# A change to a kernel

A Trainium2 kernel in raw Bass. Each change is traced through the code before it is run; then its result is given, and at the end why.

## The inputs

From the reference program:

~~~python
kernel_name = 'mk_gnn_preln_d4_gnn_r8_3c9b1d'
~~~

The reference program's inputs, by name, type and shape:

~~~text
x: float32 [6250, 128]
src: int32 [100000]
dst: int32 [100000]
edge_type_2: int32 [100000]
edge_weight1: float32 [100000, 1]
L0_gnn_Wn: float32 [128, 128]
L0_gnn_bn: float32 [128]
L0_gnn_WQ: float32 [4, 128, 128]
L0_gnn_bQ: float32 [4, 128]
L0_gnn_WK: float32 [4, 128, 128]
L0_gnn_bK: float32 [4, 128]
L0_gnn_WV: float32 [4, 128, 128]
L0_gnn_bV: float32 [4, 128]
L0_gnn_WO: float32 [4, 128, 128]
L0_gnn_bO: float32 [4, 128]
L0_gnn_ln_g: float32 [4, 128]
L0_gnn_ln_b: float32 [4, 128]
L0_gnn_Wout: float32 [128, 128]
L0_gnn_bout: float32 [128]
L1_gnn_Wk: float32 [128, 128]
L1_gnn_bk: float32 [128]
L1_gnn_Wq: float32 [128, 128]
L1_gnn_bq: float32 [128]
L1_gnn_Wv: float32 [128, 128]
L1_gnn_bv: float32 [128]
L1_gnn_a_rel: float32 [2, 8, 16, 16]
L1_gnn_m_rel: float32 [2, 8, 16, 16]
L1_gnn_p_rel: float32 [2, 8]
L1_gnn_Wa: float32 [128, 128]
L1_gnn_ba: float32 [128]
L1_gnn_skip: float32 []
L2_gnn_W: float32 [256, 128]
L2_gnn_b: float32 [128]
L3_gnn_W: float32 [128, 128]
L3_gnn_b: float32 [128]
~~~

## The kernel

This version passes the check below. Parts that the changes do not touch are left out, as marked.

~~~python
from contextlib import ExitStack
import numpy as np
import concourse.bass as bass
from concourse import mybir
F32 = mybir.dt.float32
BF16 = mybir.dt.bfloat16
I32 = mybir.dt.int32
F16 = mybir.dt.float16
ALU = mybir.AluOpType
ACT = mybir.ActivationFunctionType
AX = mybir.AxisListType
RMAX = bass.bass_isa.ReduceOp.max
P = 128
# ... lines 14 to 21 left out
ECOL = NCH + 4 * CH
# ... lines 23 to 25 left out
S = 16
# ... lines 27 to 32 left out
NG = 2 * EPOCH * NEP
# ... lines 34 to 41 left out
RUNC = RUNG * S
# ... lines 43 to 47 left out
DCAP = 40
DREST = 32
DCOLS = -(-(DCAP + (DENSE - 1) * DREST) // S) * S
UNIT = 7
UNITS = T // UNIT
# ... lines 53 to 56 left out
def ds(a, n):
    return bass.ds(a, n)
# ... lines 59 to 61 left out
    def __init__(self, engine, sem, first=0):
        self.engine, self.sem, self.first, self.n = engine, sem, first, 0
# ... lines 64 to 67 left out
    def wait(self, back=0):
# ... lines 69 to 82 left out
def psum(nc, ctx, name, shape, dtype=F32):
    return ctx.enter_context(nc.psum_tensor(fresh(nc, name), shape, dtype))
# ... lines 85 to 93 left out
    k.after = buf(nc, p, "after", [P, P])
# ... lines 95 to 117 left out
def edge_layout(nc, c, k, so, src, dst, kind, weight):
# ... lines 119 to 123 left out
    with ExitStack() as s:
        m = open_stage(nc, s, ["blank", "loaded", "converted"])
        raw = {n: buf(nc, s, f"{n}_raw", [P, ECOL], I32) for n in ("src", "dst", "kind")}
# ... lines 127 to 131 left out
        with nc.Block() as block:
            @block.gpsimd
            def _(pool):
                for n in ("src", "dst", "kind"):
                    pool.memset(raw[n][:], -1).then_inc(m["blank"], 1)
# ... lines 137 to 233 left out
MAPP = NG * S // WORDS
HALF = float(2.0 ** 98)
def order_nodes(nc, k, fill, empty, pieces_d, deg, place, words_d, resets_d, sched, perm, deg_p, runs, dn):
    with ExitStack() as s:
# ... lines 238 to 271 left out
        before = buf(nc, s, "map_before", [T, WORDS], BF16)
# ... lines 273 to 287 left out
        earlier = buf(nc, s, "run_earlier", [P, P])
# ... lines 289 to 297 left out
        with nc.Block() as block:
# ... lines 299 to 310 left out
            def _(dve):
# ... lines 312 to 438 left out
                columns = tm[0:MAPP].rearrange("p (g s) -> p g s", s=S)
# ... lines 440 to 518 left out
            def _(sp):
                sp.wait_ge(m["run_filled"], 1)
                sp.dma_start(key[0:WHOLE, NCH:NCH + 1], key[1:WHOLE + 1, 0:1], allow_slow_non_contiguous=True).then_inc(m["run_next"], 16)
                sp.dma_start(key[WHOLE:P - 1, NCH:NCH + 1], key[WHOLE + 1:P, 0:1], allow_slow_non_contiguous=True).then_inc(m["run_next"], 16)
# ... lines 523 to 541 left out
def lay_runs(nc, k, runs, list_d, x_d, w_d, b_d, table_d):
    with ExitStack() as s:
# ... lines 544 to 547 left out
        loaded = [m[f"loaded{g}"] for g in range(NGT)]
# ... lines 549 to 570 left out
        with nc.Block() as block:
# ... lines 572 to 580 left out
            def _(dve):
# ... lines 582 to 603 left out
                for t in range(T):
                    column = dve.value_load(runs.column[0:1, t:t + 1], min_val=0, max_val=RUNC)
# ... lines 606 to 885 left out
NEAR = 12
# ... lines 887 to 898 left out
SC = 16
# ... lines 900 to 907 left out
SLICES = TURN_ALL + 2
# ... lines 909 to 917 left out
def list2_buffers(nc, c):
# ... lines 919 to 922 left out
    so.earlier = buf(nc, c, "sort_earlier", [P, P])
# ... lines 924 to 937 left out
    so.list_d = nc.dram_tensor("list_out_d", [LIST2, 1], F32, kind="Internal").ap()
# ... lines 939 to 1112 left out
def near_edges(nc, k, so, chunks, sweeps):
    with ExitStack() as s:
        m = open_stage(nc, s, ["own", "made", "listed", "spread", "turned", "ready", "facts", "stored"])
        listed = buf(nc, s, "near_listed", [T, 2, NEAR, P])
# ... lines 1117 to 1139 left out
        with nc.Fori(0, turns) as e:
            with nc.Block() as block:
                @block.sync
                def _(sp):
                    for r in range(2):
                        sp.dma_start(listed[:, r].rearrange("t c p -> t (c p)"), so.regions_d[r * T:(r + 1) * T, ds(e * CHUNK, NEARP)]
                                     ).then_inc(m["listed"], 16)
# ... lines 1147 to 1151 left out
                    for r in range(2):
                        for i in range(REST):
                            rest = so.regions_d[(1 + i) * ROWS2 + r * T:(1 + i) * ROWS2 + (r + 1) * T]
                            n = min(NEARP - i * FARC * P, FARC * P)
                            sp.dma_start(rest[:, ds(e * CHUNK + NEARP, n)],
                                         listed[:, r].rearrange("t c p -> t (c p)")[:, i * FARC * P:i * FARC * P + n]).then_inc(m["stored"], 16)
# ... lines 1158 to 1165 left out
                def _(dve):
                    own = Steps(dve, m["own"])
                    wide = [T, NEAR, P]
                    dve.wait_ge(m["listed"], 32)
                    own(dve.tensor_copy(whole[:], listed[:, 0]))
# ... lines 1171 to 1184 left out
                    own(dve.scalar_tensor_tensor(real, listed[:, 0], 0.0, inside[:], ALU.is_lt, ALU.is_gt))
# ... lines 1186 to 1188 left out
                    own(dve.tensor_tensor(listed[:, 0], listed[:, 0], real, ALU.mult))
# ... lines 1190 to 1198 left out
                def _(pe):
                    pe.wait_ge(m["spread"], 1)
                    for c in range(NEAR):
                        pe.transpose(facts_ps[:, 0, c, 0:T], lane[:, c, :], k.ident[0:T, 0:T])
                        mm = pe.transpose(facts_ps[:, 1, c, 0:T], listed[:, 1, c, :], k.ident[0:T, 0:T])
# ... lines 1204 to 1223 left out
def tile_pass(nc, k, mode, table_d, so, chunks, sweeps, rows_d, residual_d=None):
    weigh = mode == "weigh"
    with ExitStack() as s:
        m = open_stage(nc, s, ["own", "zeroed", "hot", "weighted", "summed", "taken", "passed", "halves",
# ... lines 1228 to 1230 left out
                       + [f"listed{g}" for g in range(NGT)] + [f"got{b}" for b in range(RB)]
                       + ["late_weighted"]
                       + [f"late{p}" for p in range(len(PARTS) - 1)])
        listed = [m[f"listed{g}"] for g in range(NGT)]
# ... lines 1235 to 1297 left out
        with nc.Fori(0, turns) as e, nc.Fori(0, again) as again_i:
            with nc.Block() as block:
                @block.sync
                def _(sp):
                    def lists(g):
                        for r in range(2):
                            sp.dma_start(packed[:, r, g * GT:(g + 1) * GT, :],
                                         so.regions_d[ds(again_i * ROWS2 + (r * T + g * GT), GT), ds(e * CHUNK + NEARP, FARC * P)]
                                         .rearrange("t (p c) -> p t c", c=FARC)).then_inc(listed[g], 16)
                    def rows_of_window(t):
                        if t >= 2:
                            sp.wait_ge(m["near_hot"], HOTS * (t - 1))
                        sp.dma_start(window[t % 2][:].rearrange("p c j -> p (c j)"),
                                     so.window_d[ds(e * T + t, 1)].rearrange("a n -> (a n)").partition_broadcast(P)
# ... lines 1312 to 1353 left out
                def _(dve):
# ... lines 1355 to 1360 left out
                    def unpack(g):
                        ts = slice(g * GT, (g + 1) * GT)
                        dve.wait_ge(listed[g], 32)
# ... lines 1364 to 1462 left out
                def _(act):
# ... lines 1464 to 1482 left out
                    for t in range(T + 4):
# ... lines 1484 to 1498 left out
                        if weigh and t < T:
                            if t % GT == 0:
                                act.wait_ge(listed[t // GT], 32)
# ... lines 1502 to 1594 left out
def edge_pass(nc, k, mode, table_d, table_rows, width, list_d, words_d, resets_d, sched, fetch=None, sort=None, room=None, dn=None):
    B = PAIRS
    R = 1 if mode == "attend" else 16
# ... lines 1598 to 1601 left out
    with ExitStack() as s:
        m = open_stage(nc, s, ["own", "listed0", "listed1", "read0", "read1", "scored", "powered", "weighted", "routed", "summed",
                               "block_summed", "sum_taken", "passed", "dve_passed", "pe_passed", "fetched", "sorted", "totals", "before",
                               "spread", "placed", "evicted", "scattered", "x_loaded0", "x_loaded1", "xt_ps", "xt", "asked", "asked_ps", "asked_t",
                               "mask0", "mask1", "dense_ps", "masked", "dense_power", "power_ps", "power_t", "dense_summed", "dense_taken"]
                       + [f"got{q}{b}" for q in range(2) for b in range(B)])
        listed, read = [m["listed0"], m["listed1"]], [m["read0"], m["read1"]]
# ... lines 1609 to 1639 left out
        nothing = buf(nc, s, "nothing", [P, W if mode == "attend" else HW], BF16)
        if mode == "attend":
# ... lines 1642 to 1645 left out
            power_t = [buf(nc, s, f"dense_power_t{h}", [P, 4, P]) for h in range(2)]
            asked = buf(nc, s, "dense_asked", [P, P])
            asked_t = buf(nc, s, "dense_asked_t", [P, P])
            least = buf(nc, s, "dense_least", [P, UNITS + 1])
            shrink = buf(nc, s, "dense_shrink", [P, UNITS])
# ... lines 1651 to 1657 stand in the diff
            total = psum(nc, s, "ps_total", [P, 2, 3, 512], F32)
        if sort is not None:
            so, layer = sort
            mine = buf(nc, s, "sort_mine", [P, 2, SC])
# ... lines 1662 to 1682 left out
        with nc.Block() as block:
            @block.vector
            def _(dve):
# ... lines 1686 to 1688 left out
                if mode == "attend":
                    for q in range(2):
                        dve.memset(rows[q][:, :, P:P + 1], 1.0)
                    dve.memset(k.x1[:, :, P:P + 1], 1.0)
                    dve.memset(least[:, 0:1], BIG)
                if sort is not None:
# ... lines 1695 to 1702 left out
        with nc.Fori(0, epochs) as e:
            pairs = nc.values_load(sched[0:1, ds(e, 1)], min_val=LEAST_PAIRS if dn is None else LEAST_DENSE, max_val=EPOCH)
            ahead = 0 if dn is None else nc.values_load(sched[0:1, NEP + 1:NEP + 2], min_val=0, max_val=2 * EPOCH)
            def turns(engine, body):
                if sort is not None:
# ... lines 1708 to 1715 left out
            with nc.Block() as block:
                @block.sync
                def _(sp):
                    def mask(i, u):
                        r = u % 2
                        sp.wait_ge(m["power_ps"], i * (2 * UNITS) + (2 if u < 2 else 2 * u))
                        sp.dma_start(masked[r][:], masks_of[ds(i, 1), :, u * UW:(u + 1) * UW].rearrange("a p c -> (a p) c")
                                     ).then_inc(loaded_masks[r], 16)
                    def body(i, sorting, d, part):
                        for q in range(2):
                            g = e * (2 * EPOCH) + (i * 2 + q)
                            if dn is not None:
# ... lines 1728 to 1730 left out
                            sp.dma_start(meta[q][:].rearrange("p s r -> p (s r)"),
                                         list_d[ds(g, 1)].rearrange("a p r -> (a p) r")).then_inc(listed[q], 16)
                            sp.dma_start(words[q][:], words_d[ds(g, 1), :]).then_inc(listed[q], 16)
                            sp.dma_start(resets[q][:, 1:S + 1], resets_d[ds(g, 1), :].rearrange("a s -> (a s)").partition_broadcast(P)
                                         ).then_inc(listed[q], 16)
                            if d is not None:
# ... lines 1737 to 1742 stand in the diff
                        for q in range(2):
                            pool.wait_ge(listed[q], i * 48 + 48)
                            if mode == "attend":
                                pool.wait_ge(m["weighted"], (i * 2 + (q + 1)) * WG)
                                pool.sem_inc(m["passed"], 1)
                            for j in range(S):
                                if mode == "heads" and j % HS == 0:
                                    pool.wait_ge(m["weighted"], (i * 2 + q) * WG + (j // HS + 1))
                                    pool.sem_inc(m["passed"], 1)
# ... lines 1752 to 1758 stand in the diff
                                                            ).then_inc(m["scattered"], 16)
                    if sort is not None:
                        pool.dma_start(so.list_d[0:P], so.lane[:]).then_inc(m["scattered"], 16)
                    turns(pool, body)
                    if sort is not None:
                        pool.wait_ge(m["scattered"], 16 * TURNS + 16)
                @block.tensor
                def _(pe):
# ... lines 1767 to 1777 left out
                    if sort is not None:
# ... lines 1779 to 1790 left out
                        pe.matmul(count_ps, totals[:].rearrange("p r t -> p (r t)"), so.one_bf[:], start=True, stop=True,
                                  skip_group_check=True).then_inc(m["placed"], 1)
                    def load_words(i, q):
                        pe.wait_ge(listed[q], i * 48 + 48)
# ... lines 1795 to 1804 stand in the diff
                                    pe.wait_ge(m["routed"], (i * 2 + q) * B + (j // 2 + 1))
                                else:
                                    pe.wait_ge(m["weighted"], (i * 2 + (q + 2)) * B + (j // 2 + 1))
                            part = pe.snap(within(step_of(loaded, j), 2))
                            mm = pe.matmul(total[:, q, ds(part, 1), 0:W].rearrange("p a w -> p (a w)"), k.ident[:], wide[:, j % WS, :],
                                           start=False, stop=True, skip_group_check=True)
                            if mode == "heads" and j % 2 == 1:
                                mm.then_inc(m["block_summed"], 1)
                        if mode == "attend" and columns[-1] == S - 1:
                            mm.then_inc(m["summed"], 1)
                    def turn_queries(i):
                        pe.wait_ge(m["asked"], i + 1)
                        pe.wait_ge(m["power_t"], i * (2 * UNITS) + 1)
                        pe.transpose(power_ps[:, 0:P], asked[:], k.ident[:]).then_inc(m["asked_ps"], 1)
                        pe.wait_ge(m["asked_t"], i + 1)
                    def scores(i, u):
                        pe.wait_ge(m["masked"], i * UNITS + (u + 1))
                        t0 = u * UNIT
                        pe.matmul(dense_ps[:, 0, :].rearrange("p (t c) -> p t c", c=P), asked_t[:], xt[:, t0:t0 + 4, :],
                                  start=True, stop=True)
                        pe.matmul(dense_ps[:, 1, 0:UW - 512].rearrange("p (t c) -> p t c", c=P), asked_t[:], xt[:, t0 + 4:t0 + UNIT, :],
                                  start=True, stop=True).then_inc(m["dense_ps"], 1)
                    def turn_powers(i, u, h):
                        if h == 0:
                            pe.wait_ge(m["dense_power"], i * UNITS + (u + 1))
                        pe.wait_ge(m["power_t"], i * (2 * UNITS) + (2 * u + h + 1))
                        for j in range((4, UNIT - 4)[h]):
                            c = 4 * h + j
                            mm = pe.transpose(power_ps[:, j * P:(j + 1) * P], masked[u % 2][:, c * P:(c + 1) * P], k.ident[:])
                        mm.then_inc(m["power_ps"], 1)
# ... lines 1835 to 1844 stand in the diff
                        if d is not None:
                            for u in UNITS_OF[part]:
                                if u not in (4, UNITS - 1):
                                    scores(d, u + 1)
                                turn_powers(d, u, 0)
                                if u not in (0, 4):
                                    dense_sums(d, u - 1, 1)
                                turn_powers(d, u, 1)
# ... lines 1853 to 1862 stand in the diff
                            else:
                                add_columns(i, 0, loaded, range(S // 2, S))
                                turn_queries(d + 1)
                                scores(d + 1, 0)
                            place(i)
                            add_columns(i, 1, load_words(i, 1), range(S))
                            return
                        for q in range(2):
                            if sorting:
                                (count_earlier, place)[q](i)
                            add_columns(i, q, load_words(i, q), range(S))
                    if mode == "attend":
                        for n in range(XGROUPS):
# ... lines 1876 to 1879 left out
                            for t in range(4 * n, min(4 * n + 4, T)):
                                mm = pe.transpose(dense_ps[:, n % 2, (t - 4 * n) * P:(t - 4 * n + 1) * P], k.x1[:, t, 0:P], k.ident[:])
                            mm.then_inc(m["xt_ps"], 1)
                        pe.wait_ge(m["xt"], XGROUPS)
                        turn_queries(0)
                        scores(0, 0)
                    turns(pe, body)
# ... lines 1887 to 1897 stand in the diff
                    def weigh_columns(i, q, columns):
                        if columns[0] == 0:
                            act.wait_ge(m["powered"], i * 2 + (q + 1))
                            act.wait_ge(m["summed"], i * 2 + (q + 2))
                        for j in columns:
                            ins = act.activation(wide[:, j, :], rows[q][:, j, :], ACT.Copy, scale=power[q][:, 0, j + 1:j + 2])
                            if j % 2 == 1:
                                ins.then_inc(m["weighted"], 1)
                    def dense_powers(i, u):
                        act.wait_ge(m["masked"], i * UNITS + (u + 2))
                        act.activation(shrink[:, u:u + 1], least[:, u:u + 1], ACT.Exp, bias=least[:, u + 1:u + 2], scale=-1.0)
                        act.activation(masked[u % 2][:], masked[u % 2][:], ACT.Exp, bias=least[:, u + 1:u + 2], scale=-1.0
                                       ).then_inc(m["dense_power"], 1)
# ... lines 1911 to 1913 left out
                    def powers_over(i, u, h):
                        act.wait_ge(m["power_ps"], i * (2 * UNITS) + (2 * u + h + 3))
                        act.wait_ge(m["dense_summed"], i * (2 * UNITS) + (2 * u + h + 1))
                        n = (4, UNIT - 4)[h]
                        act.copy(power_t[h][:, 0:n, :], power_ps[:, 0:n * P].rearrange("p (t c) -> p t c", c=P)).then_inc(m["power_t"], 1)
                    def body(i, sorting, d, part):
                        if d is not None:
                            if part == 0:
# ... lines 1922 to 1934 stand in the diff
                                weigh_columns(i, 0, range(S // 2, S))
                                queries_over(d + 1)
                            powers(i, 1)
                            weigh_columns(i, 1, range(S))
                            return
                        for q in range(2):
                            powers(i, q)
                            if mode == "attend":
                                weigh_columns(i, q, range(S))
# ... lines 1944 to 1964 left out
                def _(dve):
# ... lines 1966 to 1990 left out
                    if mode == "attend":
                        dve.sem_inc(m["masked"], 1)
                        dve.sem_inc(m["power_ps"], 2)
                        dve.sem_inc(m["power_t"], 1)
                        dve.sem_inc(m["dense_summed"], 2)
                        dve.sem_inc(m["dense_taken"], 1)
                    def mask_scores(i, u):
                        dve.wait_ge(m["dense_ps"], i * UNITS + (u + 1))
                        dve.wait_ge(loaded_masks[u % 2], i * (16 * len(range(u % 2, UNITS, 2))) + 16 * (u // 2 + 1))
                        dve.wait_ge(m["masked"], i * UNITS + (u + 1))
                        dve.sem_inc(m["dve_passed"], 1)
                        dve.tensor_tensor_reduce(masked[u % 2][:], dense_ps[:].rearrange("p b c -> p (b c)")[:, 0:UW], masked[u % 2][:],
                                                 1.0, least[:, u:u + 1], ALU.add, ALU.min, least[:, u + 1:u + 2]).then_inc(m["masked"], 1)
                    def add_dense(i, u):
                        dve.wait_ge(m["dense_summed"], i * (2 * UNITS) + (2 * u + 4))
# ... lines 2006 to 2014 stand in the diff
                        dve.wait_ge(m["dense_taken"], i * UNITS + (UNITS + 1))
                        dve.sem_inc(m["dve_passed"], 1)
                        dve.tensor_tensor(k.acc[:, ds(place, 1), 0:W].rearrange("p a w -> p (a w)"), dense[:],
                                          dn.there[:, ds(i, 1)].to_broadcast([P, W]), ALU.mult)
                    def ask(i):
                        tile = k.q[:, ds(i, 1), 0:P] if i is not None else k.q[:, 0:1, 0:P]
# ... lines 2021 to 2023 left out
                    def dense_step(d, part, q, j):
                        if (part, q, j) == ASK_AT:
                            ask(d + 1)
                        for u in range(UNITS):
                            if MASK_AT[u] == (part, q, j):
                                mask_scores(d, u)
                            if TAKE_AT[u] == (part, q, j):
# ... lines 2031 to 2033 left out
                    def sort_step(own, i, turn, column, step):
                        if step == 0:
                            own(dve.tensor_tensor(mine[:, 1], so.facts[:, 0, ds(column, SC)], so.sign[:, ds(turn, 1)].to_broadcast([P, SC]), ALU.mult))
# ... lines 2037 to 2039 left out
                            own(dve.scalar_tensor_tensor(mine[:, 1], so.hi[:, ds(column, SC)], 1.0, mine[:, 0], ALU.add, ALU.mult))
# ... lines 2041 to 2054 left out
                        if step == 4:
                            own(dve.tensor_copy(facts_ps, so.facts[:, :, ds(column, SC)]))
# ... lines 2057 to 2084 left out
                    def body(i, sorting, d, part):
                        for q in range(2):
                            own = Steps(dve, m["own"], i * (2 * PER + 1) + q * PER)
                            if d is not None:
# ... lines 2089 to 2091 left out
                            dve.wait_ge(listed[q], i * 48 + 48)
# ... lines 2093 to 2095 left out
                            if q == 0:
                                late = first_tile(dve.value_load(late_word[0:1, 0:1], min_val=0, max_val=64 * 4 ** PAIRS - 1))
                                if sorting:
                                    turn = layer * (TURNS - 1) + i
                                    column = dve.value_load(so.slice[0:1, ds(turn, 1)], min_val=0, max_val=SLICES) * SC
# ... lines 2101 to 2104 left out
                            for j in range(S):
# ... lines 2106 to 2116 left out
                                if sorting and j % 2 == 1:
                                    sort_step(sown, i, turn, column, q * B + j // 2)
                                if d is not None:
# ... lines 2120 to 2148 left out
                            if d is not None:
# ... lines 2150 to 2156 left out
                            if d is not None:
# ... lines 2158 to 2173 left out
                        assert not sorting or sown.n == SORT_STEPS, sown.n
# ... lines 2175 to 2184 left out
            if fetch is not None:
                nc.sync.wait_ge(m["fetched"], 16 * FETCHED[fetch[2]])
            close_stage(nc, m)
XGROUPS = -(-T // 4)
UNITS_OF = ((0, 1, 2, 3), (4, 5, 6))
MASKS_OF = (((0, 1), (2, 3)), ((4, 5), (6,)))
MASK_AT = ((0, 0, -1), (0, 0, 8), (0, 0, 13), (0, 1, 3), (0, 1, 11), (1, 0, 4), (1, 0, 12))
TAKE_AT = ((0, 0, 14), (0, 1, 4), (0, 1, 12), (1, 0, 3), (1, 0, 13), (1, 1, 2), (1, 1, 10))
ASK_AT = (1, 1, 5)
GT = 7
NGT = T // GT
EPS = 1e-5
def scatter_rows(pool, k, m, done, rows, table_d):
    for t in range(T):
        if t % GT == 0:
# ... lines 2200 to 2210 left out
def split_bias(dve, m, row, parts, rest, first=0):
    own = Steps(dve, m["split"], first)
    own(dve.tensor_copy(parts[:, 0, :], row))
    own.wait()
    own(dve.tensor_tensor(rest[:], row, parts[:, 0, :], ALU.subtract))
# ... lines 2216 to 2222 left out
def linear(nc, k, prepare, weights, finish, bias, width=P, names=(), per_prepare=0, per_finish=0, extra=None,
# ... lines 2224 to 2227 left out
    with ExitStack() as s:
# ... lines 2229 to 2244 left out
        with nc.Block() as block:
            @block.vector
            def _(dve):
                own = Steps(dve, m["own"])
                def first_half(g):
                    if take is not None:
# ... lines 2251 to 2256 left out
                def second_half(g):
                    if take is None:
# ... lines 2259 to 2261 left out
                    if take is None and not early_taken:
# ... lines 2263 to 2308 left out
            def _(act):
# ... lines 2310 to 2314 left out
                if act_extra is not None:
                    act_extra(act, m, b, 0)
                turned(0)
                with act.Fori(0, NGT - 1) as g:
                    if act_extra is not None:
                        act_extra(act, m, b, g + 1)
                    turned(g + 1)
                    if late_act is not None:
                        late_act(act, m, b, g)
                if late_act is not None:
                    late_act(act, m, b, NGT - 1)
            if extra is not None:
# ... lines 2327 to 2329 left out
            if sp_extra is not None:
# ... lines 2331 to 2334 left out
def tl(array, g, w=None):
    return array[:, ds(g * GT, GT), :] if w is None else array[:, ds(g * GT, GT), 0:w]
# ... lines 2337 to 2368 left out
def row(v, l=None):
    return v.rearrange("(a n) -> a n", a=1)
GB = 4
FETCHED = {False: 9, True: 7}
NGB = -(-T // GB)
# ... lines 2374 to 2397 stand in the diff
    W2 = P if last else P + 1
    with ExitStack() as s:
        m = open_stage(nc, s, ["own", "shares", "raw_ps", "raw", "made_ps", "made", "spread_ps", "weighed", "turned_ps", "turned",
                               "summed_ps", "stat", "rooted", "scale", "normed", "stored", "rows_ps", "rows", "out_ps", "out_taken",
                               "scattered", "marked", "unmarked"] + [f"kept{g}" for g in range(NGB if last else 0)])
# ... lines 2403 to 2423 left out
        sum_ps = [psum(nc, s, f"lt_sum{r}", [P, GB, P], F32) for r in range(2)]
        rows_ps = psum(nc, s, "lt_rows", [P, GB, P], F32)
        next_ps = rows_ps
        out_ps = psum(nc, s, "lt_out", [P, GB, P if last else 256], F32)
        w2 = k.w1 if last else wz
        with nc.Block() as block:
            @block.sync
            def _(sp):
                sp.wait_ge(m["unmarked"], 2)
                of_group = k.marks_d[:, 0:(NGB - 1) * GB * P].rearrange("r (g j p) -> r j g p", j=GB, p=P)
                for j in range(GB):
                    sp.dma_start(k.marks[32 * j:32 * j + 2, 0:NGB - 1, :], of_group[:, j]).then_inc(m["marked"], 16)
                    sp.dma_start(add4[32 * j + 1:32 * j + 2, j, :], I["L0_gnn_bO"][ds(l, 1)]).then_inc(m["marked"], 16)
                sp.dma_start(k.marks[0:2, NGB - 1, :], k.marks_d[:, (NGB - 1) * GB * P:NPAD]).then_inc(m["marked"], 16)
            @block.tensor
            def _(pe):
                for r, n in enumerate(made):
                    pe.transpose(w_ps[:, r, :], k.raw[n][:], k.ident[:])
                pe.matmul(w_ps[0:BROWS, 3, :], k.bv[:].to_broadcast([P, BROWS]), k.raw["WO"][:], start=True, stop=True).then_inc(m["raw_ps"], 1)
                pe.wait_ge(m["raw"], 1)
                pe.matmul(made_ps[:, 0, :], wt["WV"][:, 0:P], k.raw["WO"][:], start=True, stop=True).then_inc(m["made_ps"], 1)
                def next_weights():
                    if not last:
                        pe.wait_ge(m["raw"], 4)
                        both = next_ps[:].rearrange("p a b -> p (a b)")
                        pe.matmul(both[:, 0:P + 1], wt["WQ"][:, 0:P], wt["WK"][:], start=True, stop=True)
                        pe.matmul(both[0:1, 2 * P:3 * P + 1], k.bq[:], wt["WK"][:], start=True, stop=True).then_inc(m["made_ps"], 1)
                def spread_bias():
                    if not last:
                        pe.wait_ge(m["made"], 3)
                    b_row = k.b1[:] if last else bz[:]
                    pe.matmul(made_ps[:].rearrange("p a b -> p (a b)")[:, P:P + W2], k.ones[0:1, :], b_row, start=True, stop=True
                              ).then_inc(m["spread_ps"], 1)
                for i in range(NGB + 4):
# ... lines 2458 to 2465 left out
                    if 0 <= i - 1 < NGB:
                        g = i - 1
                        pe.wait_ge(m["turned"], g + 1)
                        if g == 0:
                            pe.wait_ge(m["made"], 1)
                            pe.wait_ge(m["marked"], 16 * (2 * GB + 1))
                            pe.wait_ge(m["raw"], 2)
# ... lines 2473 to 2475 left out
                        pe.matmul(sum_ps[g % 2][:, 0:n, :], k.ident[:], k.h[:, g * GB:g * GB + n, :], start=True, stop=False,
                                  skip_group_check=True)
                        pe.matmul(sum_ps[g % 2][:, 0:n, :], k.marks[0:BROWS, g, :], add4[0:BROWS, 0:n, :], start=False, stop=False,
                                  skip_group_check=True)
                        for j in range(n):
                            mm = pe.matmul(sum_ps[g % 2][:, j, :], at[g % 2][:, j, :], wvo[:], start=False, stop=True, skip_group_check=True)
# ... lines 2482 to 2486 left out
                    if 0 <= i - 3 < NGB:
# ... lines 2488 to 2491 left out
                        elif not last:
# ... lines 2493 to 2505 left out
            def _(act):
# ... lines 2507 to 2515 left out
                for i in range(NGB + 4):
# ... lines 2517 to 2529 left out
                    if 0 <= i - 2 < NGB:
# ... lines 2531 to 2534 left out
                        for j, t in enumerate(group_tiles(g)):
                            ins = act.activation(z[g % 2][:, j, :], sum_ps[g % 2][:, j, :], ACT.Identity, bias=nb[g % 2][:, j:j + 1],
# ... lines 2537 to 2546 left out
            def _(dve):
# ... lines 2548 to 2551 left out
                if not last:
                    own(dve.tensor_copy(wt["WK"][:, P:P + 1], k.bk[:]))
# ... lines 2554 to 2556 left out
                dve.tensor_copy(wt["WV"][:, 0:P], w_ps[:, 0, :]).then_inc(m["raw"], 1)
# ... lines 2558 to 2562 left out
                dve.tensor_copy(add4[BROWS - 2:BROWS - 1, GB - 1, :], w_ps[BROWS - 2:BROWS - 1, 3, :]).then_inc(m["raw"], 1)
                dve.wait_ge(m["made_ps"], 1)
                dve.tensor_copy(wvo[:], made_ps[:, 0, :]).then_inc(m["made"], 1)
                for r, n in enumerate(made[1:]):
                    dve.tensor_copy(wt[n][:, 0:P], w_ps[:, r + 1, :]).then_inc(m["raw"], 1)
                def next_weights():
                    if not last:
# ... lines 2570 to 2577 left out
                for i in range(NGB + 4):
# ... lines 2579 to 2587 left out
                    if 0 <= i - 1 < NGB:
# ... lines 2589 to 2591 left out
                        for j in range(n):
                            own(dve.bn_stats(stats[:, j, :], sum_ps[g % 2][:, j, :]))
# ... lines 2594 to 2612 left out
                    if 0 <= i - 4 < NGB:
# ... lines 2614 to 2618 left out
                        if last:
# ... lines 2620 to 2627 left out
            if last:
# ... lines 2629 to 2635 left out
            if not last:
# ... lines 2637 to 2650 left out
        loaded = [m[f"loaded{g}"] for g in range(NGT)]
# ... lines 2652 to 2705 left out
def heads_weights(nc, k, I):
    with ExitStack() as s:
# ... lines 2708 to 2712 left out
        bk = buf(nc, s, "hw_bk", [P, 1])
        bv = buf(nc, s, "hw_bv", [P, 1])
# ... lines 2715 to 2720 left out
        with nc.Block() as block:
# ... lines 2722 to 2725 left out
            def _(sp):
                sp.wait_ge(m["blank"], 1)
                for r in range(2):
                    for h in range(8):
                        d = slice(h * D_HEAD, (h + 1) * D_HEAD)
                        sp.dma_start(mix[d, 2 * r, d], I["L1_gnn_a_rel"][r, h]).then_inc(m["loaded"], 16)
                sp.dma_start(pr[:].rearrange("p r h -> p (r h)"),
                             I["L1_gnn_p_rel"].rearrange("r h -> (r h)").partition_broadcast(P)).then_inc(m["loaded"], 16)
                for o, n in ((wk[:], "Wk"), (wv[:], "Wv"), (k.w1[:], "Wq")):
                    sp.dma_start(o, I[f"L1_gnn_{n}"]).then_inc(m["loaded"], 16)
                for o, n in ((bk[:], "bk"), (bv[:], "bv")):
                    sp.dma_start(o, I[f"L1_gnn_{n}"].rearrange("(p n) -> p n", n=1), allow_slow_non_contiguous=True
                                 ).then_inc(m["loaded"], 16)
                sp.dma_start(k.b1[:], row(I["L1_gnn_bq"])).then_inc(m["loaded"], 16)
                sp.wait_ge(m["loaded"], 16 * 39)
            @block.scalar
            def _(act):
                act.wait_ge(m["blank"], 1)
                for r in range(2):
                    for h in range(8):
                        d = slice(h * D_HEAD, (h + 1) * D_HEAD)
                        act.dma_start(mix[d, 2 * r + 1, d], I["L1_gnn_m_rel"][r, h]).then_inc(m["loaded"], 16)
# ... lines 2748 to 2763 left out
            def _(pe):
# ... lines 2765 to 2769 left out
                for c in range(4):
                    wt, bc = ((wkt, bk), (wvt, bv))[c % 2]
# ... lines 2772 to 2776 left out
def heads_project(nc, k):
    with ExitStack() as s:
# ... lines 2779 to 2796 left out
        with nc.Block() as block:
# ... lines 2798 to 2831 left out
            def _(pe):
                pe.matmul(kv_ps[:, 0, :], k.ones[0:1, :], k.bkv[:], start=True, stop=True)
                pe.matmul(kv_ps[:, 1, 0:P], k.ones[0:1, :], k.b1[:], start=True, stop=True).then_inc(m["biased_ps"], 1)
# ... lines 2835 to 2837 left out
                with pe.Fori(0, NGT) as g:
# ... lines 2839 to 2844 left out
                    for j in range(GT):
                        mm = pe.matmul(q_ps[:, j, :], at[:, j, :], k.w1[:], start=True, stop=True)
# ... lines 2847 to 2897 left out
def take_nodes(nc, k, I, deg, dn, list_d):
    with ExitStack() as s:
        m = open_stage(nc, s, ["loaded", "turned", "split0", "split1", "gated", "powered", "own", "given", "weights_ps", "weights",
                               "made_ps", "made", "biased_ps", "biased", "turned_ps", "rows_turned", "multiplied", "taken",
                               "marked", "marks_ps", "marks", "laid", "cleared", "listed", "counted", "logs", "numbered", "addressed",
                               "scat0", "scat1"] + [f"got{g}" for g in range(NGT)])
        got = [m[f"got{g}"] for g in range(NGT)]
        raw = buf(nc, s, "late_raw", [P, P])
# ... lines 2906 to 2908 left out
        w = {n: buf(nc, s, f"w_{n}", [P, P]) for n in ("WQ", "WK")}
        wt = {n: buf(nc, s, f"wt_{n}", [P, P + 1]) for n in ("WQ", "WK")}
        bq = buf(nc, s, "bq_col", [P, 1])
# ... lines 2912 to 2929 left out
        earlier = buf(nc, s, "dense_earlier", [P, DCAP, DCAP])
# ... lines 2931 to 2938 left out
        with nc.Block() as block:
# ... lines 2940 to 2966 left out
            def _(sp):
                sp.dma_start(dmeta[:].rearrange("p (g s) r -> p g (s r)", s=S), list_d[0:DCOLS // S].rearrange("g p r -> p g r")
                             ).then_inc(m["listed"], 16)
# ... lines 2970 to 2978 left out
                sp.dma_start(gate[:, 0:1], I["L1_gnn_skip"].partition_broadcast(P)).then_inc(m["gated"], 16)
# ... lines 2980 to 2996 left out
            def _(dve):
# ... lines 2998 to 3033 left out
                dve.wait_ge(m["listed"], 16)
                for t in range(DENSE):
                    n = DREST if t else DCAP
                    column = dve.value_load(dn.column[0:1, t:t + 1], min_val=0, max_val=DCOLS - DCAP)
# ... lines 3038 to 3079 left out
            def _(pe):
# ... lines 3081 to 3100 left out
                pe.matmul(made[0:1, 256:256 + P + 1], bq[:], wt["WK"][:], start=True, stop=True).then_inc(m["made_ps"], 1)
# ... lines 3102 to 3107 left out
                pe.transpose(small[:, 3, :], raw[:], k.ident[:]).then_inc(m["turned"], 1)
# ... lines 3109 to 3114 left out
def gnn_kernel(nc, I, out_d):
    with ExitStack() as c:
# ... lines 3117 to 3124 left out
        L = Bag()
# ... lines 3126 to 3130 left out
        dn.sched, dn.row = words[:, 0:SCHED], words[:, SCHED:SCHED + DENSE]
        dn.column, dn.turns = words[:, SCHED + DENSE:SCHED + 2 * DENSE], words[:, SCHED + 2 * DENSE:]
# ... lines 3133 to 3174 left out
        both = buf(nc, c, "x_rows", [P, T * (P + 1)])
        k.x = both[:, 0:T * P].rearrange("p (t c) -> p t c", c=P)
        k.x1 = both[:].rearrange("p (t c) -> p t c", c=P + 1)
# ... lines 3178 to 3183 left out
        k.w1 = buf(nc, c, "w1", [P, P])
# ... lines 3185 to 3191 left out
        k.b1 = buf(nc, c, "b1", [1, P])
# ... lines 3193 to 3197 left out
        listed = (L.list_d[0:NG * P * S].rearrange("(g p s) r -> g p (s r)", p=P, s=S),
# ... lines 3199 to 3263 left out
~~~

## The check

Each version is built for the chip and then run in the instruction-level simulator with its race detector on. The run must end, and the outputs must be finite and agree with the reference within bounds. A version can fail by a data race, a semaphore race, a deadlock, NaN or inf, wrong values, a read of memory that it has not written, or a refusal by the build. The simulator fills memory that was never written with NaN and refuses most reads of bytes that still belong to an earlier tile. The race detector takes semaphore waits and drains, with what follows from them, as order. Queue order serves between TensorE's matmuls and transposes, except in the row-tile case below; on another engine it does not order a compute instruction's write after an earlier compute instruction's read, whatever the distance. It also counts as data races, when nothing orders them, two engines on one PSUM bank and 32-partition quadrant, reads included; two matmuls from different row tiles of one tiling mode into one bank and quadrant; and two Pool instructions in which different Q7 cores both read or both write the same 16 partitions, the cores being counted from each operand's start partition. A wait on an engine's compute instruction covers its earlier compute instructions. Most reads of SBUF or PSUM bytes last written under another tensor's name are refused, padding included.

## Change 1, to the kernel above

~~~diff
--- before.py
+++ after.py
@@ -1651,7 +1651,7 @@
             dense = buf(nc, s, "dense_rows", [P, P + 1])
             dense_ps = psum(nc, s, "dense_scores", [P, 2, 512], F32)
             power_ps = psum(nc, s, "dense_turned", [P, 512], F32)
-            sum_ps = psum(nc, s, "dense_sums", [P, 512], F32)
+            sum_ps = psum(nc, s, "dense_sums", [P, 2, 256], F32)
             loaded_masks = [m["mask0"], m["mask1"]]
             masks_of = k.masks_d[0:DSPARE].rearrange("(t p c) r -> t p (c r)", p=P, c=NPAD)
         else:
@@ -1737,6 +1737,8 @@
                                 for u in MASKS_OF[part][q]:
                                     mask(d, u)
                     turns(sp, body)
+                    if fetch is not None:
+                        fetch_layer(sp, m, k, *fetch)
                 @block.gpsimd
                 def _(pool):
                     def body(i, sorting, d, part):
@@ -1752,7 +1754,7 @@
                                 pool.indirect_dma_start(rows[q][:, j, 0:width], None, table_d,
                                                         bass.IndirectOffsetOnAxis(meta[q][:, j, number:number + 1], 0)
                                                         ).then_inc(got[q][j // 2], 16)
-                                if sorting and (q, j) == (1, 3):
+                                if sorting and (q, j) == (1, S - 1):
                                     pool.wait_ge(m["evicted"], i + 1)
                                     pool.sem_inc(m["passed"], 1)
                                     pool.indirect_dma_start(so.list_d, bass.IndirectOffsetOnAxis(so.idx[:], 0), so.stretch[:], None
@@ -1795,10 +1797,13 @@
                         pe.sem_inc(m["pe_passed"], 1)
                         loaded = [pe.value_load(words[q][0:1, w:w + 1], min_val=0, max_val=64 * 4 ** PAIRS - 1) for w in range(2)]
                         pe.sem_inc(read[q], 1)
+                        return loaded
+                    def clear_sums(i, q):
                         pe.wait_ge(m["sum_taken"], i * 2 + (q + 1))
                         clear(q)
-                        return loaded
                     def add_columns(i, q, loaded, columns):
+                        if columns[0] == 0:
+                            clear_sums(i, q)
                         for j in columns:
                             if j % 2 == 0:
                                 if mode == "heads":
@@ -1835,10 +1840,10 @@
                     def dense_sums(i, u, h):
                         pe.wait_ge(m["power_t"], i * (2 * UNITS) + (2 * u + h + 2))
                         if h == 0:
-                            pe.wait_ge(m["dense_taken"], i * UNITS + (u + 1))
+                            pe.wait_ge(m["dense_taken"], i * UNITS + max(u, 1))
                         n = (4, UNIT - 4)[h]
                         for j in range(n):
-                            mm = pe.matmul(sum_ps[:, 0:P + 1], power_t[h][:, j, :], k.x1[:, u * UNIT + 4 * h + j, :],
+                            mm = pe.matmul(sum_ps[:, u % 2, 0:P + 1], power_t[h][:, j, :], k.x1[:, u * UNIT + 4 * h + j, :],
                                            start=(h == 0 and j == 0), stop=(h == 1 and j == n - 1))
                         mm.then_inc(m["dense_summed"], 1)
                     def body(i, sorting, d, part):
@@ -1853,10 +1858,11 @@
                                 dense_sums(d, u, 0)
                                 if u in (0, 4):
                                     count_earlier(i)
-                                if u == 2 or u == UNITS - 1:
                                     loaded = load_words(i, 0)
-                                if u in (2, 3, UNITS - 1):
-                                    add_columns(i, 0, loaded, range(S // 2, S) if u == 3 else range(S // 2))
+                                if u == 2:
+                                    add_columns(i, 0, loaded, range(S))
+                                if u == UNITS - 1:
+                                    add_columns(i, 0, loaded, range(S // 2))
                             dense_sums(d, UNITS_OF[part][-1], 1)
                             if part == 0:
                                 scores(d, 5)
@@ -1887,11 +1893,10 @@
                 @block.scalar
                 def _(act):
                     if mode == "attend":
+                        act.wait_ge(listed[0], 48)
                         for h, (t0, t1) in enumerate(((0, 24), (24, T))):
                             act.dma_start(k.x1[:, t0:t1, 0:P], table_d[t0 * P:t1 * P].rearrange("(t p) c -> p t c", p=P)
                                           ).then_inc(m[f"x_loaded{h}"], 16)
-                    if fetch is not None:
-                        fetch_layer(act, m, k, *fetch)
                     def powers(i, q):
                         act.wait_ge(m["scored"], i * 2 + (q + 2))
                         act.activation(power[q][:], expo[q][:, :, 0:S + 1], ACT.Exp).then_inc(m["powered"], 1)
@@ -1922,13 +1927,16 @@
                                 dense_powers(d, 0)
                             for u in UNITS_OF[part]:
                                 powers_over(d, u, 0)
-                                if u not in (3, UNITS - 1):
+                                if u not in (2, 3, UNITS - 1):
                                     dense_powers(d, u + 1)
                                 powers_over(d, u, 1)
-                                if u == 2 or u == UNITS - 1:
+                                if u == 2:
                                     powers(i, 0)
-                                if u in (2, 3, UNITS - 1):
-                                    weigh_columns(i, 0, range(S // 2, S) if u == 3 else range(S // 2))
+                                    weigh_columns(i, 0, range(S))
+                                    dense_powers(d, 3)
+                                if u == UNITS - 1:
+                                    powers(i, 0)
+                                    weigh_columns(i, 0, range(S // 2))
                             if part == 0:
                                 dense_powers(d, 4)
                             else:
@@ -2006,9 +2014,9 @@
                         dve.wait_ge(m["dense_taken"], i * UNITS + (u + 1))
                         dve.sem_inc(m["dve_passed"], 1)
                         if u == 0:
-                            dve.tensor_copy(dense[:], sum_ps[:, 0:P + 1]).then_inc(m["dense_taken"], 1)
+                            dve.tensor_copy(dense[:], sum_ps[:, 0, 0:P + 1]).then_inc(m["dense_taken"], 1)
                         else:
-                            dve.scalar_tensor_tensor(dense[:], dense[:], shrink[:, u:u + 1], sum_ps[:, 0:P + 1], ALU.mult, ALU.add
+                            dve.scalar_tensor_tensor(dense[:], dense[:], shrink[:, u:u + 1], sum_ps[:, u % 2, 0:P + 1], ALU.mult, ALU.add
                                                      ).then_inc(m["dense_taken"], 1)
                     def keep_dense(i):
                         place = dve.value_load(dn.row[0:1, ds(i, 1)], min_val=0, max_val=T)
@@ -2374,24 +2382,24 @@
 BROWS = 32 * (GB - 1) + 2
 def group_tiles(g):
     return range(g * GB, min(g * GB + GB, T))
-def fetch_layer(act, m, k, I, l, last):
+def fetch_layer(sp, m, k, I, l, last):
     def matrix(n, j):
         return I[f"L0_gnn_{n}"][ds(j, 1)].rearrange("a i j -> (a i) j")
     def column(n, j):
         return I[f"L0_gnn_{n}"][ds(j, 1)].rearrange("a (p n) -> (a p) n", n=1)
-    act.dma_start(k.raw["WV"][:], matrix("WV", l)).then_inc(m["fetched"], 16)
-    act.dma_start(k.raw["WO"][:], matrix("WO", l)).then_inc(m["fetched"], 16)
-    act.dma_start(k.bv[:], column("bV", l), allow_slow_non_contiguous=True).then_inc(m["fetched"], 16)
+    sp.dma_start(k.raw["WV"][:], matrix("WV", l)).then_inc(m["fetched"], 16)
+    sp.dma_start(k.raw["WO"][:], matrix("WO", l)).then_inc(m["fetched"], 16)
+    sp.dma_start(k.bv[:], column("bV", l), allow_slow_non_contiguous=True).then_inc(m["fetched"], 16)
     for n, o in (("ln_g", k.gb), ("ln_b", k.bb)):
-        act.dma_start(o[:], I[f"L0_gnn_{n}"][ds(l, 1)].rearrange("a n -> (a n)").partition_broadcast(P)).then_inc(m["fetched"], 16)
+        sp.dma_start(o[:], I[f"L0_gnn_{n}"][ds(l, 1)].rearrange("a n -> (a n)").partition_broadcast(P)).then_inc(m["fetched"], 16)
     if last:
-        act.dma_start(k.w1[:], I["L0_gnn_Wout"]).then_inc(m["fetched"], 16)
-        act.dma_start(k.b1[:], row(I["L0_gnn_bout"])).then_inc(m["fetched"], 16)
+        sp.dma_start(k.w1[:], I["L0_gnn_Wout"]).then_inc(m["fetched"], 16)
+        sp.dma_start(k.b1[:], row(I["L0_gnn_bout"])).then_inc(m["fetched"], 16)
         return
-    act.dma_start(k.raw["WQ"][:], matrix("WQ", l + 1)).then_inc(m["fetched"], 16)
-    act.dma_start(k.raw["WK"][:], matrix("WK", l + 1)).then_inc(m["fetched"], 16)
-    act.dma_start(k.bq[:], column("bQ", l + 1), allow_slow_non_contiguous=True).then_inc(m["fetched"], 16)
-    act.dma_start(k.bk[:], column("bK", l + 1), allow_slow_non_contiguous=True).then_inc(m["fetched"], 16)
+    sp.dma_start(k.raw["WQ"][:], matrix("WQ", l + 1)).then_inc(m["fetched"], 16)
+    sp.dma_start(k.raw["WK"][:], matrix("WK", l + 1)).then_inc(m["fetched"], 16)
+    sp.dma_start(k.bq[:], column("bQ", l + 1), allow_slow_non_contiguous=True).then_inc(m["fetched"], 16)
+    sp.dma_start(k.bk[:], column("bK", l + 1), allow_slow_non_contiguous=True).then_inc(m["fetched"], 16)
 def layer_turn(nc, k, I, l, last):
     x_d = I["x"]
     made = ["WV"] if last else ["WV", "WQ", "WK"]
~~~

### Trace

1. The hunks, in order.
 - `sum_ps` goes from `[P, 512]` to `[P, 2, 256]` F32, the same bytes in two halves.
 - `fetch_layer` is issued from `sp` after `turns(sp, body)`.
 - Pool's sort scatter moves from (q, j) = (1, 3) to (1, S - 1), touching `evicted`, `passed` and `scattered`.
 - `clear(q)` and its `sum_taken` wait leave `load_words` for `clear_sums`, called by `add_columns` when `columns[0] == 0`.
 - `dense_sums` waits `max(u, 1)` instead of `u + 1` on `dense_taken`, and writes half `u % 2`.
 - In PE's body `load_words(i, 0)` runs at u in (0, 4), and all S columns are added at u == 2.
 - ACT gains `act.wait_ge(listed[0], 48)` and loses `fetch_layer`.
 - ACT weighs all S columns at u == 2, with `dense_powers(d, 3)` after them.
 - `add_dense` reads half 0 or half `u % 2`.
 - `fetch_layer` renames its engine.

2. Bytes of `sum_ps`: 2 x 256 x 4 = 2048 per partition, as 512 x 4 was. A bank is 2 KiB per partition, so the two halves together make one bank's worth, not two banks. A product is 129 columns, 516 bytes, and fits a half of 1024 bytes. Shapes agree: `sum_ps[:, u % 2, 0:P + 1]` is [128, 129], the same as `dense`. No size or operand fault here.

3. Values of `dense_taken`. DVE starts it with `dve.sem_inc(m["dense_taken"], 1)`, and each `add_dense` adds 1. With UNITS = 7 and i = 0, after `add_dense(0, u)` it is u + 2. The old wait `u + 1` before group u meant that `add_dense(u - 1)` had finished. The new wait gives:
 - u = 0: 1 (the initial value; for i = 1 it is 8, so group 6 of the previous turn was taken);
 - u = 1: 1, which the initial value meets;
 - u = 2: 2, so only `add_dense(0)` is done;
 - u = 6: 6, so only up to `add_dense(4)`.
 By addresses the halves are safe: group u overwrites the half last used by u - 2, which was taken.

4. Can PE write one half while DVE reads the other? PE at u = 1 runs `scores(d, 2)`, `turn_powers(d, 1, 0)`, `dense_sums(d, 0, 1)`, `turn_powers(d, 1, 1)`, `dense_sums(d, 1, 0)`. `add_dense(0, 0)` waits `dense_summed` >= 4; the initial value is 2 and group 0 adds 2, so it may start exactly when `dense_sums(d, 0, 1)` ends. PE's next write to the bank is `dense_sums(d, 1, 0)`, into half 1. The old `dense_taken` wait kept that write off until the copy was over; the new one is met already.

5. Could another chain order them? The waits before `dense_sums(d, 1, 0)`:
 - `turn_powers(d, 1, 1)` and `dense_sums(d, 1, 0)` both wait `power_t` >= 4, made by `powers_over(d, 1, 0)`.
 - That ACT copy waits `power_ps` >= 5, from `turn_powers(d, 1, 0)`, and `dense_summed` >= 3, from `dense_sums(d, 0, 0)`.
 - `turn_powers(d, 1, 0)` waits `dense_power` >= 2, from `dense_powers(d, 1)`, which waits `masked` >= 3, the mask of unit 1.
 - `scores(d, 2)` also waits `masked` >= 3.
 DVE does mask 1 at `MASK_AT[1]` = (0, 0, 8), and takes group 0 at `TAKE_AT[0]` = (0, 0, 14), later in its stream. A wait on DVE's mask 1 covers only earlier DVE instructions, so it does not include the take. None of these waits names the take's completion.

6. Is it the same at other trips? For u = 2, the PE chain needs mask 2 at (0, 0, 13), and the new wait gives the take of group 0 at (0, 0, 14); the take of group 1 is at (0, 1, 4), after both. For u = 3 it needs mask 3 at (0, 1, 3) and take 1 at (0, 1, 4), against take 2 at (0, 1, 12). For u = 6 it needs mask 6 at (1, 0, 12) and take 4 at (1, 0, 13), against take 5 at (1, 1, 2). The overlap is left open at every one of these trips; u = 0 alone is closed by i * 7 + 1.

7. Does the disjoint half help? The matmul output and the DVE read both span 128 partitions, all four quadrants, in one 2 KiB bank. The Trainium skill's PSUM page says a TensorE write and a VectorE read of one bank and quadrant collide even at disjoint columns; it asks for a guard by bank and quadrant, not by address. The check counts this as a data race. Bank placement of `sum_ps` is not printed, but 2048 bytes is a full bank for a tensor used as one matmul target before.

8. Does `start=True` of group u clear anything alive? It clears has_written bits of the whole bank, including group u - 1's half. On PE, `dense_sums(d, u - 1, 1)` with its `stop` precedes it, so no later add needs those bits, and the data stay. Values would hold.

9. Does the ACT and PE reorder deadlock? PE at u = 2 reaches `add_columns` after `dense_sums(d, 2, 0)`, which needs `powers_over(d, 2, 0)`. ACT's `powers_over(d, 2, 1)` needs `power_ps` >= 8, from `turn_powers(d, 2, 1)`, and `dense_summed` >= 6, from `dense_sums(d, 1, 1)`; both stand before `add_columns` on PE. ACT then weighs, and PE's adds follow the weights. `dense_powers(d, 3)` needs mask 3, which needs `scores(d, 3)`, issued at the head of PE's u = 2. `turn_powers(d, 3, 0)` comes after the adds and waits for `dense_powers(d, 3)`, which comes after the weights. No printed cycle; the DVE lines that raise `scored` are left out.

10. Count of `clear`: part 0 calls `add_columns` with columns 0 to 15 once for q = 0; part 1 calls 0 to 7 and then 8 to 15, and only the first clears. One clear per q as before. `load_words` at u = 0 and u = 4 sets `loaded` for both parts before its first use.

11. Fetch on `sp`: the same number of increments of 16 on `fetched`, with the epoch's final wait on `nc.sync` after the block. Plain DMAs are legal there. The Pool scatter moves later and keeps one `passed` increment; the `evicted` producer is left out, and a later wait asks the same value. ACT's new wait on `listed[0]` of 48 is met by three DMAs of turn 0 (3 x 16).

12. Weighing: steps 4 to 7 leave a PE write and a DVE read of one PSUM bank unordered from u = 1 of the first dense turn, visible without relying on a schedule. Nothing else printed fails earlier. The forecast is a data race as a PSUM bank conflict on `sum_ps`.

Verdict before the run: it fails with a data race (chance of passing: 4 in 100).

### Result

The version failed with a data race.

~~~text
PsumBankConflict: PSUM bank conflict (core 0): PE WRITE(dense_sums_4797) and the earlier DVE READ(dense_sums_4797) both use PSUM bank 5, partitions 0-31, and nothing orders them: the earlier instruction is DVE instruction #884 and engine PE is only synchronized with DVE instructions through #867.
Prior Instruction I-8117 : DVE TensorCopy out=[dt.float32@dense_rows_4794_set:[[129, 128], [1, 129]]] in=[dt.float32@dense_sums_4797_set:[[512, 128], [1, 129]]]  update:S[dense_taken_4748]++1
Current Instruction I-5712 :  PE Matmult wait:S[dense_taken_4748]>=R[PE_tmp_5632] out=[dt.float32@dense_sums_4797_set+256:[[512, 128], [1, 129]]] in=[dt.float32@x_rows_3514_set+903:[[6321, 128], [1, 129]], dt.float32@dense_power_t0_4788_set:[[512, 128], [1, 128]]] start_tensor_calc=True stop_tensor_calc=False tile_size=(128, 128) tile_position=(0, 0) 
~~~

## Trying a fix

Steps 3, 4 and 7 found this: the refused write, at `sum_ps` offset 256, is odd group's half; the earlier read is group 0's `add_dense` copy, DVE #884, while PE is synchronized only through #867, both on bank 5. PE must wait for the previous take; separate banks would need unprinted space.

~~~diff
--- before.py
+++ after.py
@@ -1841,5 +1841,5 @@
                         pe.wait_ge(m["power_t"], i * (2 * UNITS) + (2 * u + h + 2))
                         if h == 0:
-                            pe.wait_ge(m["dense_taken"], i * UNITS + max(u, 1))
+                            pe.wait_ge(m["dense_taken"], i * UNITS + (u + 1))
                         n = (4, UNIT - 4)[h]
                         for j in range(n):
~~~

With `u + 1`, group u waits for the take of group u - 1, or of the previous turn's group 6 at u = 0, so no matmul enters the bank during a DVE read. The takes depend on earlier sums only, so the wait closes no cycle with the moved columns. The halves, fetch, scatter and column order stay. The remaining risk is a left-out line behind the moved scatter or ACT's new `listed[0]` wait. Chance of passing: 83 in 100.

The patched version passed the check.

The pass confirms the restored `u + 1` wait, and the check showed no second fault; the patched version was not run on a chip. The patch cures the fault and gives up the overlap of PE's next group with DVE's take, so the two halves of `sum_ps` no longer let the engines overlap. The forecast's "The takes depend on earlier sums only" is false: each take also follows DVE's earlier work, as take 1 at (0, 1, 4) follows mask 3 at (0, 1, 3).

## Why change 1 failed

The rule that decides the case stands in the check's text and on the PSUM page of the Trainium skill: two engines are kept apart by bank and 32-partition quadrant, not by address. Before the change, the wait for `i * UNITS + (u + 1)` put every take before PE's next group, so one bank was enough.

On a chip an overlap of the two would harm the result: that page measures `PSUM_COLLISION` for a TensorE write against a VectorE read, disjoint columns included, and says that colliding readers mostly get wrong data. The overlap was not run on a chip.

The trace in hindsight. The forecast of the trace was right. Steps 4, 5 and 7 decided it: the weakened wait, no other chain covering the take, and one bank for both halves. Step 7 inferred the placement and the message confirms it. Step 5's list passes over `count_earlier(i)` and `load_words(i, 0)`, which PE also runs before `dense_sums(d, 1, 0)`, at u = 0. The waits of `count_earlier` are left out of the print; the message shows that no wait of PE reached the copy. Step 9 rested on left-out DVE lines for `scored`. The patched version keeps every other edit of the change, so for the check its pass settles the doubts on the reorder, the moved clear, the fetch on `sp` and the later scatter together, none of them tested alone.

To carry over. Before loosening a wait between two engines' accesses to PSUM, reads included, check that the accesses lie in different banks or 32-partition quadrants, or that another chain of waits orders them. Disjoint columns of one bank are not enough.
